# A change to a kernel

A Trainium2 kernel in raw Bass. Each change is traced through the code before it is run; then its result is given, and at the end why.

## The inputs

From the reference program:

~~~python
kernel_name = 'mk_xattn_seq_d2_seqx_r4_0fff61'
~~~

The reference program's inputs, by name, type and shape:

~~~text
x: float32 [16, 256, 512]
ctx_2048: float32 [16, 256, 512]
L0_xattn_w_q: float32 [512, 512]
L0_xattn_w_k: float32 [512, 512]
L0_xattn_w_v: float32 [512, 512]
L0_xattn_w_o: float32 [512, 512]
L0_xattn_alpha: float32 []
L1_xattn_theta_w: float32 [128, 256]
L1_xattn_theta_b: float32 [128]
L1_xattn_phi_w: float32 [128, 256]
L1_xattn_phi_b: float32 [128]
L1_xattn_g_w: float32 [128, 256]
L1_xattn_g_b: float32 [128]
L1_xattn_w_w: float32 [256, 128]
L1_xattn_w_b: float32 [256]
L1_xattn_bn_gamma: float32 [256]
L1_xattn_bn_beta: float32 [256]
L1_xattn_bn_mean: float32 [256]
L1_xattn_bn_var: float32 [256]
~~~

## The kernel

This version passes the check below. Parts that the changes do not touch are left out, as marked.

~~~python
from contextlib import ExitStack
import numpy as np
import concourse.bass as bass
from concourse import mybir
from concourse.alu_op_type import AluOpType as ALU
ACT = mybir.ActivationFunctionType
AX = mybir.AxisListType
F32 = mybir.dt.float32
F32R = mybir.dt.float32r
P = 128
B, L, S, H = 16, 256, 256, 512
CI = 128
PAIRS = B // 2
KH, KL, KS = H // P, L // P, S // P
EPS = 1e-5
IDLE_PRODUCTS = 8
SQUARE = 32
BLOCKS = P // SQUARE
SCALE = float(H) ** -0.5
W_B, GAMMA, BETA, MEAN, VAR, THETA_B, PHI_B, G_B, N_COL = 0, 2, 4, 6, 8, 10, 11, 12, 13
ROW_PHI_B, ROW_GAMMA, ROW_VAR, ROW_ALPHA, N_ROW = 0, CI, CI + L, CI + 2 * L, CI + 2 * L + 1
def two_stage_cross_attention(nc, x, x_t, ctx_n, ctx_t, w_q, w_k, w_v, w_o_t, g_w, phi_n, phi_w_t, theta_w_t,
                              w_w_t, cols, rows, out):
    with ExitStack() as stack:
        def sb(name, shape, dt=F32):
            return stack.enter_context(nc.sbuf_tensor(name, shape, dt))
        def split(name, shape):
            return sb(name + "_hi", shape, F32R), sb(name + "_lo", shape, F32R)
        def sem(name):
            return stack.enter_context(nc.semaphore(name))
# ... lines 31 to 46 left out
        moved = nc.dram_tensor("moved", [2, BLOCKS, BLOCKS, SQUARE, KL * KS * SQUARE], F32).ap()
        gram_moved = nc.dram_tensor("gram_moved", [2, BLOCKS, BLOCKS, SQUARE, KS * KS * SQUARE], F32).ap()
        phi_moved = nc.dram_tensor("phi_moved", [BLOCKS, BLOCKS, SQUARE, 2 * KS * SQUARE], F32).ap()
        u = split("u", [P, 2 * KS, CI])
        t1 = split("t1", [P, 2, L])
        theta = split("theta", [P, 2, H])
        qk = split("qk", [P, KH, H])
        ov = split("ov", [P, KH, H])
        phi_w = split("phi_w", [P, KS, CI])
        theta_w = split("theta_w", [P, KL, CI])
        wg_sides = sb("wg_sides", [P, KS, 2, L], F32R)
        wg = wg_sides[:, :, 0], wg_sides[:, :, 1]
        g_bias = sb("g_bias", [P, CI])
        wg_bias = sb("wg_bias", [P, L])
        gram_raw = sb("gram_raw", [P, 2, KS, S])
        gram = split("gram", [P, KS, 2, S])
        phi_rows = sb("phi_rows", [P, S])
        sum_sides = sb("sum_sides", [P, KS, 2, 2], F32R)
        col = sb("col", [P, N_COL])
        row = sb("row", [P, N_ROW])
        std_col = sb("std_col", [P, KL])
        bn_col = sb("bn_col", [P, KL])
# ... lines 69 to 77 left out
        sums_moved = nc.dram_tensor("sums_moved", [2, P, KS], F32).ap()
        sum_rows = row[:, ROW_GAMMA:ROW_GAMMA + 2 * S].rearrange("p (b s) -> p b s", b=2)
        pT_raw = probs[:].rearrange("p b t (q a) -> p b (t q) a", a=P).rearrange(
            "p b q (x a) -> p b q x a", a=SQUARE)
        setup_raw = blocks[:].rearrange("p b j x a -> p (b j x a)")
        phi_raw = setup_raw[:, 0:KS * CI].rearrange("p (k n) -> p k n", k=KS)
        theta_raw = setup_raw[:, KS * CI:KS * CI + KL * CI].rearrange("p (k n) -> p k n", k=KL)
        setup_rows = probs[:].rearrange("p b t s -> p (b t s)")
        std_row, bn_row = setup_rows[:, 0:L], setup_rows[:, L:2 * L]
        t1_raw = blocks[:, 0].rearrange("p j x a -> p (j x a)").rearrange("p (b l) -> p b l", b=2)
        late_raw = phi_blocks[:].rearrange("p j x a -> p (j x a)")
        g_raw, ww_raw = late_raw[:, 0:S], late_raw[:, S:S + L]
        early_u = [t[:].rearrange("p x n -> p (x n)") for t in u]
        g_parts = [t[:, 0:S] for t in early_u]
        g_bias_parts = [t[:, S:S + CI] for t in early_u]
        ww_parts = [t[:, 0] for t in t1]
        def by_k(t):
            return t.rearrange("p a k n -> p (a k) n")
        def as_k(t):
            return t.rearrange("p b k l -> p (b k l)").rearrange("p (k n) -> p k n", k=KH)
        wk_raw, wq_raw = by_k(xb[:]), as_k(cT_raw[:])
        wv_raw, wo_raw = as_k(xT_raw[:]), by_k(c_raw[:])
        t_flat = t_sides[:].rearrange("p k b h s -> p (k b h s)")
        wk = [t_flat[:, n * KH * H:(n + 1) * KH * H].rearrange("p (k n) -> p k n", k=KH) for n in range(2)]
# ... lines 102 to 104 left out
        banks = stack.enter_context(nc.psum_tensor("bank", [P, 8, 512], F32))
        bank = [banks[:, n] for n in range(8)]
        SCORE_BANK = [slice(0, 2), slice(4, 6)]
        VO_BANK = [[2, 3], [6, 7]]
        PHI_BANK, FIRST_PHI_BANK, FIRST_V_BANK = 2, 6, 7
        DELTA_BANK = [[2, 3], [4, 5]]
        TT_BANK = [2, 4, 0, 7]
        THETA_BANK = [3, 5]
        T1_BANK = slice(4, 6)
        OUT_BANK = [[1, 6], [4, 5]]
        GRAM_BANK = [[0, 1], [6, 7]]
        WG_BANK, WG_BIAS_BANK = 3, 2
        FIRST_T1_BANK = slice(6, 8)
        LAST_T1_BANK = [slice(4, 5), 2]
        LAST_THETA_BANK = [0, 1]
        LAST_OUT_BANK = [[6, 7], slice(4, 6), slice(2, 4)]
        OV_ORDER = [2, 3, 0, 1]
        WEIGHT_HALF = [slice(0, H // 2), slice(H // 2, H)]
        w_loaded = [None] + [sem(f"w_loaded{n}") for n in range(1, 2 * KH)]
        first_lhs_loaded = [sem(f"first_lhs_loaded{n}") for n in range(2)]
        first_rhs_loaded = [sem(f"first_rhs_loaded{n}") for n in range(2)]
        first_rhs_hi = sem("first_w_rhs_hi")
        params_loaded = sem("params_loaded")
        small_w_loaded = sem("small_w_loaded")
# ... lines 129 to 136 left out
        cT_hi, cT_lo = sem("cT_hi_made"), sem("cT_lo_made")
        c_summed = sem("c_summed")
        phi_rows_loaded = sem("phi_rows_loaded")
        sums_stored, sums_loaded = sem("c_sums_stored"), sem("c_sums_loaded")
        sums_weighted = sem("c_sums_weighted")
        sums_hi, sums_lo = sem("c_sums_hi_made"), sem("c_sums_lo_made")
        first_v_done, first_v_opened = sem("first_v_done"), sem("first_v_opened")
        var_made, std_made = sem("var_made"), sem("std_made")
        bn_step, ww_scaled = sem("bn_step"), sem("ww_scaled")
        ones_made = sem("ones_made")
        g_bias_made = sem("g_bias_made")
        wg_factor_hi, wg_factor_lo = sem("wg_factor_hi_made"), sem("wg_factor_lo_made")
        wg_done, wg_hi, wg_lo = sem("wg_done"), sem("wg_hi_made"), sem("wg_lo_made")
        wg_bias_made = sem("wg_bias_made")
        qk_done, qk_hi, qk_lo = sem("qk_done"), sem("qk_hi_made"), sem("qk_lo_made")
        ov_done, ov_hi, ov_lo = sem("ov_done"), sem("ov_hi_made"), sem("ov_lo_made")
        tT_done, tT_hi, tT_lo = sem("tT_done"), sem("tT_hi_made"), sem("tT_lo_made")
        gram_done, cross_copied = sem("gram_done"), sem("gram_cross_copied")
        corner_added, gram_read = sem("gram_corner_added"), sem("gram_read")
        gram_blocks_made = sem("gram_blocks_made")
# ... lines 157 to 179 left out
        def counts(eng, p, per_pair, offsets):
            return {n: per_pair * p + n if isinstance(p, int) else eng.snap(per_pair * p + n) for n in offsets}
        block = stack.enter_context(nc.Block())
        @block.sync
        def _(sp):
            def load_chunk(n, pairs):
                for dst, src, k in pairs:
                    sp.dma_start(dst[:, k, :], src[k * P:(k + 1) * P, :]).then_inc(w_loaded[n], 16)
            def load_xT(p):
                sp.dma_start(xT_raw[:], x_t[p]).then_inc(xT_loaded, 16)
            def load_cT(p):
                sp.dma_start(cT_raw[:], ctx_t[p]).then_inc(cT_loaded, 16)
            def load_c(p):
                sp.dma_start(c_raw[:], ctx_n[p]).then_inc(c_loaded, 16)
            def load_x(p, b):
                sp.dma_start(xb[:, b], x[p, :, b]).then_inc(x_loaded[b], 16)
            def store(p, b):
                sp.dma_start(out[p, :, b], xb[:, b]).then_inc(stored[b], 16)
            def send(scratch, squares, done):
                sp.dma_start(scratch.rearrange("j q i n -> (q i) j n"),
                             squares.rearrange("p j x a -> p j (x a)")).then_inc(done, 16)
            def fetch(dst, scratch, landed):
                for j in range(BLOCKS):
                    sp.dma_start(dst[j * SQUARE:(j + 1) * SQUARE].rearrange("p q x a -> p q (x a)"),
                                 scratch[j].rearrange("q i n -> i q n")).then_inc(landed, 16)
# ... lines 205 to 208 left out
            for k in range(2, KH):
                load_chunk(k, [(wk_raw, w_k, k), (wq_raw, w_q, k)])
            sp.dma_start(col[:], cols).then_inc(params_loaded, 16)
            sp.dma_start(row[:], rows.partition_broadcast(P)).then_inc(params_loaded, 16)
            for k in range(KH):
                load_chunk(KH + k, [(wv_raw, w_v, k), (wo_raw, w_o_t, k)])
            sp.dma_start(phi_raw, phi_w_t.rearrange("(k p) n -> p k n", p=P)).then_inc(small_w_loaded, 16)
            sp.dma_start(theta_raw, theta_w_t.rearrange("(k p) n -> p k n", p=P)).then_inc(small_w_loaded, 16)
            sp.dma_start(ww_raw, w_w_t).then_inc(small_w_loaded, 16)
# ... lines 218 to 241 left out
                def fetch_phi():
                    sp.wait_ge(phi_stored, turned[16])
                    fetch(phi_blocks[:], phi_moved, phi_loaded)
                def next_x(b):
                    sp.wait_ge(stored[b], 16 * p)
                    load_x(p, b)
                def send_squares(b):
                    sp.wait_ge(blocks_made, two[b + 1])
                    send(moved[b], blocks[:, b], blocks_stored[b])
                def fetch_squares(b):
                    sp.wait_ge(blocks_stored[b], turned[16])
                    fetch(pT_raw[:, b], moved[b], pT_loaded[b])
# ... lines 254 to 311 left out
        def _(pe):
            def product(dst, lhsT, rhs, k_tiles):
                for k in range(k_tiles):
                    (ahi, alo), (bhi, blo) = lhsT(k), rhs(k)
                    pe.matmul(dst, ahi, bhi, start=(k == 0), stop=False)
                    pe.matmul(dst, ahi, blo, start=False, stop=False)
                    mm = pe.matmul(dst, alo, bhi, start=False, stop=(k == k_tiles - 1))
                return mm
            def cut(parts, *at):
                return tuple(t[at] for t in parts)
            every = slice(None)
            def tile(n):
                return slice(n * P, (n + 1) * P)
            for _ in range(IDLE_PRODUCTS):
                pe.matmul(bank[7][:], nc.const_aps.tensor(1.0, (P, P), mybir.dt.bfloat16),
                          nc.const_aps.tensor(1.0, (P, H), mybir.dt.bfloat16), start=True, stop=True)
            def first_high_products():
                for n, at in enumerate(WEIGHT_HALF):
                    pe.wait_ge(first_rhs_hi, n + 1)
                    for m in range(KH):
                        if n == 0 and m % 2 == 0:
                            pe.wait_ge(lhs_hi, 1 + m // 2)
                        pe.matmul(bank[m][:, at], wk[0][:, 0, tile(m)], wq[0][:, 0, at], start=(n == 0), stop=False)
            for n, (lhs, rhs, done) in enumerate(((wk, wq, qk_done), (wv, wo, ov_done))):
                for k in range(KH):
                    for a, b in ((0, 0), (0, 1), (1, 0)):
# ... lines 338 to 345 left out
                        for m in range(KH):
                            mm = pe.matmul(bank[KH * n + m][:], lhs[a][:, k, tile(m)], rhs[b][:, k, :],
                                           start=(k == 0 and a == b), stop=(k == KH - 1 and a == 1))
                            if k == KH - 1 and a == 1:
                                mm.then_inc(done, 1)
            def t_tile(m):
                product(bank[TT_BANK[m]][:].rearrange("p (b s) -> p b s", b=2), lambda k: cut(qk, every, k, tile(m)),
                        lambda k: cut(cT, every, k),
                        KH).then_inc(tT_done, 1)
            def high_scores(b, at_k, stop=False):
                for lt in range(KL):
                    for k in at_k:
                        mm = pe.matmul(banks[:, SCORE_BANK[b]][:, lt], xT[0][:, b, k, tile(lt)],
                                       t_sides[:, k, b].rearrange("p h s -> p (h s)"),
                                       start=(k == 0), stop=(stop and k == KH - 1))
                return mm
            def low_scores(b, stop=False):
                for lt in range(KL):
                    for k in range(KH):
                        mm = pe.matmul(banks[:, SCORE_BANK[b]][:, lt, 0:S], xT[1][:, b, k, tile(lt)], tT[0][:, k, b],
                                       start=False, stop=(stop and k == KH - 1))
                return mm
            def values(b, st):
                product(bank[VO_BANK[b][st]][:], lambda k: cut(cT, every, k, b, tile(st)),
                        lambda k: cut(ov, every, k, every), KH).then_inc(vo_done, 1)
            def gram_rows(b, i):
                for k in range(KH):
                    mm = pe.matmul(bank[GRAM_BANK[b][i]][:, i * P:], cT[0][:, k, b, tile(i)],
                                   c_sides[:, k, b].rearrange("p h s -> p (h s)")[:, i * P:],
                                   start=(k == 0), stop=(k == KH - 1))
                mm.then_inc(gram_done, 1)
            def phi_gram(to_bank):
                product(bank[to_bank][:].rearrange("p (b s) -> p b s", b=2), lambda k: cut(phi_w, every, k, every),
                        lambda k: cut(gram, every, k), KS).then_inc(phi_done, 1)
            def first_v():
                pe.wait_ge(sums_lo, 1)
                for k in range(KS):
                    pe.matmul(bank[FIRST_V_BANK][:, 0:4], phi_w[0][:, k], sum_sides[:, k].rearrange("p h b -> p (h b)"),
                              start=(k == 0), stop=False)
                for k in range(KS):
                    mm = pe.matmul(bank[FIRST_V_BANK][:, 0:2], phi_w[1][:, k], sum_sides[:, k, 0], start=False,
                                   stop=(k == KS - 1))
                mm.then_inc(first_v_done, 1)
            def w_g_bias():
                for k in range(KS):
                    product(bank[WG_BANK][:, k * L:(k + 1) * L], lambda _: cut(g_parts, every, tile(k)),
                            lambda _: ww_parts, 1)
                product(bank[WG_BIAS_BANK][:, 0:L], lambda _: g_bias_parts, lambda _: ww_parts, 1).then_inc(wg_done, 1)
            def delta(b, lt):
                product(bank[DELTA_BANK[b][lt]][:], lambda k: cut(pT, every, b, lt * KS + k, every),
                        lambda k: cut(vo, every, b, k, every), KS).then_inc(delta_done, 1)
            def w_g_phi(batches, t1_banks):
                for n, b in enumerate(batches):
                    for k in range(KS):
                        pe.matmul(banks[:, t1_banks][:, n], u[0][:, 2 * b + k],
                                  wg_sides[:, k].rearrange("p h l -> p (h l)"), start=(k == 0), stop=False)
                for n, b in enumerate(batches):
                    for k in range(KS):
                        mm = pe.matmul(banks[:, t1_banks][:, n, 0:L], u[1][:, 2 * b + k], wg[0][:, k],
                                       start=False, stop=(k == KS - 1))
                    mm.then_inc(t1_done, 1)
            def last_w_g_phi():
                product(bank[LAST_T1_BANK[1]][:, 0:L], lambda k: cut(u, every, 2 + k, every),
                        lambda k: cut(wg, every, k, every), KS).then_inc(t1_done, 1)
            def theta_product(dst, b, at, rows_split):
                def x1_row(k):
                    pe.wait_ge(x1_lo, rows_split[k])
                    return cut(x1, every, b, k, at)
                product(dst, lambda k: cut(theta_w, every, k, every), x1_row, KL).then_inc(theta_done, 1)
            def theta_rows(b, rows_split):
                theta_product(bank[THETA_BANK[b]][:], b, every, rows_split)
            def output(b, ct, banks=OUT_BANK):
                product(bank[banks[b][ct]][:], lambda k: cut(t1, every, b, tile(ct)),
                        lambda k: cut(theta, every, b, every), 1).then_inc(out_done, 1)
            def last_theta(half, rows_split):
                theta_product(bank[LAST_THETA_BANK[half]][:, 0:L], 1, slice(half * L, (half + 1) * L), rows_split)
            def last_output(half, ct):
                at = slice(half * L, (half + 1) * L)
                product(banks[:, LAST_OUT_BANK[1 + half]][:, ct, 0:L], lambda k: cut(t1, every, 1, tile(ct)),
                        lambda k: cut(theta, every, 1, at), 1).then_inc(out_done, 1)
            def both_rows(b):
                for i in range(KS):
                    gram_rows(b, i)
# ... lines 429 to 431 left out
            t_tile(0)
            pe.wait_ge(ov_lo, 2)
            both_rows(1)
            pe.wait_ge(ov_lo, KH)
            t_tile(1)
            pe.wait_ge(gram_read, 1)
            t_tile(2)
            pe.wait_ge(gram_read, 2)
            t_tile(3)
            pe.wait_ge(wg_factor_lo, 3)
            pe.wait_ge(tT_lo, 2)
            w_g_bias()
            def pair(p, first=False, last=False):
                two, four = counts(pe, p, 2, [1, 2, 3, 4]), counts(pe, p, 4, [-2, 0, 1, 2, 3, 4, 5, 6])
                pe.wait_ge(tT_lo, four[3])
                pe.wait_ge(xT_lo, two[2])
                if not first:
                    pe.wait_ge(out_made, four[-2])
                high_scores(0, range(KH - 1))
                pe.wait_ge(tT_lo, four[4])
                high_scores(0, [KH - 1])
# ... lines 453 to 455 left out
                low_scores(0, stop=True).then_inc(scores_done, 1)
                low_scores(1)
                high_scores(1, range(1, KH), stop=True).then_inc(scores_done, 1)
                if first:
                    pe.wait_ge(small_lo, 2)
                    pe.wait_ge(gram_lo, 2)
                    phi_gram(FIRST_PHI_BANK)
                    first_v()
                    pe.wait_ge(wg_lo, 1)
                    pe.wait_ge(wg_bias_made, 1)
                else:
                    pe.wait_ge(phi_turned, p + 1)
                for st in range(KS):
                    values(0, st)
                if first:
                    pe.wait_ge(phi_turned, p + 1)
                    pe.wait_ge(v_made, 2)
                else:
                    pe.wait_ge(scores_summed, two[2])
# ... lines 475 to 546 left out
        def _(act):
            def hi(dst, src, made, **more):
                act.activation(dst, src, ACT.Identity, **more).then_inc(made, 1)
            for n, at in enumerate(WEIGHT_HALF):
# ... lines 551 to 559 left out
            def cT_parts(count):
                act.wait_ge(cT_loaded, count)
                for half in range(2):
                    hi(cT[0][:, 2 * half:2 * half + 2], cT_raw[:, 2 * half:2 * half + 2], cT_hi)
            def xT_part(b, count):
                act.wait_ge(xT_loaded, count)
                hi(xT[0][:, b], xT_raw[:, b], xT_hi)
            def c_sums(count):
                act.wait_ge(c_loaded, count)
                for b in range(2):
                    for k in range(KS):
                        act.activation(c_raw[:, b, k], c_raw[:, b, k], ACT.Identity,
                                       accum_out=c_sum[:, b * KS + k:b * KS + k + 1]).then_inc(c_summed, 1)
            def send_sums(count):
                act.wait_ge(c_summed, count)
                act.dma_start(sums_moved.rearrange("b p k -> p b k"),
                              c_sum[:].rearrange("p (b k) -> p b k", b=2)).then_inc(sums_stored, 16)
            def fetch_sums(count):
                act.wait_ge(sums_stored, count)
                act.dma_start(row[:, ROW_GAMMA:ROW_GAMMA + 2 * S],
                              sums_moved.rearrange("b p k -> (b p k)").partition_broadcast(P)).then_inc(sums_loaded, 16)
            def tT_part(m, count):
                act.wait_ge(tT_done, count)
                hi(tT[0][:, m], bank[TT_BANK[m]][:].rearrange("p (b s) -> p b s", b=2), tT_hi)
            def cross_copy(b, i, count):
                act.wait_ge(gram_done, count)
                hi(gram_raw[:, b, i], bank[GRAM_BANK[b][i]][:, S:2 * S], cross_copied)
# ... lines 587 to 589 left out
            cT_parts(16)
            act.wait_ge(small_w_loaded, 64)
            hi(phi_w[0][:], phi_raw, small_hi)
            hi(theta_w[0][:], theta_raw, small_hi)
            hi(g_parts[0], g_raw, wg_factor_hi)
            act.wait_ge(var_made, 2)
            act.activation(std_row, bn_row, ACT.Sqrt).then_inc(std_made, 1)
            act.activation(std_col[:], bn_col[:], ACT.Sqrt).then_inc(std_made, 1)
            act.wait_ge(ov_done, KH)
# ... lines 599 to 604 left out
                xT_part(b, 16)
            for i in range(KS):
                cross_copy(1, i, KS + i + 1)
            c_sums(16)
            act.wait_ge(c_summed, 4)
            hi(sum_sides[:, :, 0], c_sum[:].rearrange("p (b k) -> p k b", b=2), sums_hi)
            tT_part(1, 2)
            act.wait_ge(ww_scaled, 1)
            hi(ww_parts[0], ww_raw, wg_factor_hi)
            act.wait_ge(g_bias_made, 1)
            hi(g_bias_parts[0], g_bias[:], wg_factor_hi)
            for m in range(2, KH):
                tT_part(m, m + 1)
            def gram_part(b, count, pairs_read=None):
                act.wait_ge(gram_made, count)
                if pairs_read is not None:
                    act.wait_ge(phi_done, pairs_read)
                hi(gram[0][:, :, b], gram_raw[:, b], gram_hi)
            act.activation(neg_max[:, 0], std_col[:], ACT.Exp)
            for b in range(2):
                gram_part(b, KS * (b + 1))
            def pair(p, first=False, last=False):
# ... lines 627 to 629 left out
                def low_scores(b):
                    act.wait_ge(scores_done, two[b + 1])
                    if not first:
                        act.wait_ge(pT_lo, two[-1 + b])
                    hi(probs[:, b], banks[:, SCORE_BANK[b], S:2 * S], low_scores_copied)
                def exp(b):
                    act.wait_ge(neg_max_made, two[b + 1])
                    for lt in range(KL):
                        e = act.activation(probs[:, b, lt], probs[:, b, lt], ACT.Exp,
                                           bias=neg_max[:, b, lt:lt + 1], scale=SCALE,
                                           accum_out=row_sum[:, b, lt:lt + 1])
                    e.then_inc(probs_made, 1)
                def vo_part(b, st):
                    if not first:
                        act.wait_ge(delta_done, four[-2 + 2 * b])
                    act.wait_ge(vo_done, four[2 * b + st + 1])
                    hi(vo[0][:, b, st], bank[VO_BANK[b][st]][:], vo_hi)
                def pT_part(b):
                    act.wait_ge(pT_loaded[b], landed[16 * BLOCKS])
                    if not first:
                        act.wait_ge(delta_done, four[2 * b - 2])
                    hi(pT[0][:, b].rearrange("p x (q a) -> p x q a", q=BLOCKS),
                       pT_raw[:, b].rearrange("p q x a -> p x q a"), pT_hi)
                def x1_part(b, lt):
                    if lt == 0 and not first:
                        act.wait_ge(theta_done, two[-1 + b])
                    act.wait_ge(x1_made, four[2 * b + lt + 1])
                    hi(x1[0][:, b, lt], xb[:, b, lt], x1_hi)
                def u_part():
                    act.wait_ge(u_made, four[4])
                    if not first:
                        act.wait_ge(t1_done, two[0])
                    hi(u[0][:].rearrange("p x (q a) -> p x q a", q=BLOCKS),
                       phi_blocks[:].rearrange("p q x a -> p x q a"), u_hi)
                def v_sums():
                    act.wait_ge(sums_weighted, two[0])
                    for b in range(2):
                        act.activation(sum_rows[:, b], sum_rows[:, b], ACT.Identity, bias=phi_bias[:],
                                       accum_out=v[:, b:b + 1]).then_inc(v_made, 1)
                def t1_part(b):
                    act.wait_ge(t1_made, two[b + 1])
                    hi(t1[0][:, b], t1_raw[:, b], t1_hi)
                def theta_part(b):
                    act.wait_ge(theta_done, two[b + 1])
                    if not first:
                        act.wait_ge(out_done, four[2 * b - 2])
                    hi(theta[0][:, b], bank[THETA_BANK[b]][:], theta_hi, bias=col[:, THETA_B:THETA_B + 1])
                def add_out_bias(b, lt):
                    act.wait_ge(x1_lo, four[2 * b + lt + 1])
                    hi(xb[:, b, lt], xb[:, b, lt], bias_added, bias=out_bias[:, lt:lt + 1])
# ... lines 680 to 700 left out
                    act.dma_start(out[p, :, 0, 1], xb[:, 0, 1]).then_inc(tile_stored, 16)
                    act.wait_ge(out_made, four[4])
                    act.dma_start(out[p, :, 1, 0, L:H], xb[:, 1, 0, L:H]).then_inc(tile_stored, 16)
                low_scores(0)
                if not first:
                    v_sums()
                if first:
                    act.wait_ge(wg_done, 1)
                    hi(wg[0][:], bank[WG_BANK][:].rearrange("p (k l) -> p k l", k=KS), wg_hi)
                    hi(wg_bias[:], bank[WG_BIAS_BANK][:, 0:L], wg_bias_made)
                exp(0)
                low_scores(1)
                if not first:
                    u_part()
                exp(1)
                vo_part(0, 0)
                if first:
                    xT_part(0, loads[32])
                vo_part(0, 1)
# ... lines 720 to 758 left out
                    xT_part(1, loads[32])
                theta_part(1)
                if not first:
                    act.wait_ge(v_made, two[2])
                    fetch_sums(loads[16])
                for b in range(2):
                    gram_part(b, four[4 + KS * (b + 1)], pairs_done[1])
                if first:
                    act.wait_ge(bn_step, 9)
                    fetch_sums(loads[16])
                tT_part(2, four[7])
                tT_part(3, four[8])
            pair(0, first=True)
            with act.Fori(1, PAIRS - 1) as p:
                pair(p)
            pair(PAIRS - 1, last=True)
        @block.vector
        def _(dve):
            def lo(parts, hi_made, count, at, src, made):
                dve.wait_ge(hi_made, count)
                dve.tensor_tensor(parts[1][at], src, parts[0][at].bitcast(F32), ALU.subtract).then_inc(made, 1)
# ... lines 780 to 793 left out
            def cT_part(half, reached):
                at = (every, slice(2 * half, 2 * half + 2))
                lo(cT, cT_hi, reached, at, cT_raw[at], cT_lo)
            def xT_part(b, count):
                lo(xT, xT_hi, count, (every, b), xT_raw[:, b], xT_lo)
            def tT_part(m, count):
                lo(tT, tT_hi, count, (every, m), bank[TT_BANK[m]][:].rearrange("p (b s) -> p b s", b=2), tT_lo)
            def gram_squares(b, copied, corner):
                upper, lower = (bank[n][:] for n in GRAM_BANK[b])
                dve.wait_ge(cross_copied, copied[0])
                dve.tensor_tensor(gram_raw[:, b, 0, P:S], upper[:, P:S], gram_raw[:, b, 0, P:S],
                                  ALU.add).then_inc(corner_added, 1)
                dve.wait_ge(cross_copied, copied[1])
                dve.wait_ge(corner_added, corner)
                for i in range(KS):
                    t = dve.transpose(
                        gram_blocks[:, b, :, i * KS:(i + 1) * KS].rearrange("p j k a -> p k j a"),
                        gram_raw[:, b, i].rearrange("p (k j i) -> p k j i", k=KS, i=SQUARE))
                t.then_inc(gram_blocks_made, 1)
                dve.wait_ge(gram_blocks_made, corner)
                dve.tensor_tensor(gram_raw[:, b, 0, 0:P], upper[:, 0:P], gram_raw[:, b, 0, 0:P], ALU.add)
                dve.tensor_tensor(gram_raw[:, b, 1, P:S], lower[:, P:S], gram_raw[:, b, 1, P:S],
                                  ALU.add).then_inc(gram_read, 1)
            dve.wait_ge(params_loaded, 32)
            dve.tensor_scalar(bn_row, row[:, ROW_VAR:ROW_VAR + L], EPS, None, ALU.add).then_inc(var_made, 1)
            dve.tensor_scalar(bn_col[:], col[:, VAR:VAR + KL], EPS, None, ALU.add).then_inc(var_made, 1)
            for m in range(KH):
                lo(qk, qk_hi, m + 1, (every, m), bank[m][:], qk_lo)
            for half in range(2):
                cT_part(half, half + 1)
            lo(phi_w, small_hi, 1, (every,), phi_raw, small_lo)
            lo(theta_w, small_hi, 2, (every,), theta_raw, small_lo)
            dve.wait_ge(ones_made, 1)
            dve.tensor_scalar(g_bias[:], g_bias[:], col[:, G_B:G_B + 1], None, ALU.mult).then_inc(g_bias_made, 1)
            dve.tensor_scalar(phi_bias[:], col[:, PHI_B:PHI_B + 1], float(H) / S, None, ALU.mult).then_inc(bn_step, 1)
            dve.tensor_scalar(phi_h[:], col[:, PHI_B:PHI_B + 1], float(H), None, ALU.mult).then_inc(bn_step, 1)
            dve.wait_ge(std_made, 2)
            dve.reciprocal(bn_row, std_row).then_inc(bn_step, 1)
            dve.reciprocal(bn_col[:], std_col[:]).then_inc(bn_step, 1)
            for n, m in enumerate(OV_ORDER):
                dve.wait_ge(ov_hi, n + 1)
                dve.scalar_tensor_tensor(out=ov[1][:, m, :], in0=bank[KH + m][:], scalar=row[:, ROW_ALPHA:ROW_ALPHA + 1],
                                         in1=ov[0][:, m, :].bitcast(F32), op0=ALU.mult,
                                         op1=ALU.subtract).then_inc(ov_lo, 1)
            gram_squares(0, [1, 2], 1)
            tT_part(0, 1)
            for b in range(2):
                xT_part(b, b + 1)
            gram_squares(1, [3, 4], 2)
            tT_part(1, 2)
            dve.wait_ge(bn_step, 4)
            dve.scalar_tensor_tensor(out=bn_row, in0=bn_row, scalar=1.0 / H, in1=row[:, ROW_GAMMA:ROW_GAMMA + L],
                                     op0=ALU.mult, op1=ALU.mult).then_inc(bn_step, 1)
            dve.tensor_tensor(bn_col[:], bn_col[:], col[:, GAMMA:GAMMA + KL], ALU.mult).then_inc(bn_step, 1)
            dve.tensor_tensor(out_bias[:], col[:, W_B:W_B + KL], col[:, MEAN:MEAN + KL], ALU.subtract).then_inc(bn_step, 1)
            dve.wait_ge(bn_step, 7)
            dve.tensor_tensor(ww_raw, ww_raw, bn_row, ALU.mult).then_inc(ww_scaled, 1)
            dve.tensor_tensor(out_bias[:], out_bias[:], bn_col[:], ALU.mult).then_inc(bn_step, 1)
            dve.wait_ge(bn_step, 8)
            dve.tensor_tensor(out_bias[:], out_bias[:], col[:, BETA:BETA + KL], ALU.add).then_inc(bn_step, 1)
            dve.wait_ge(bn_step, 9)
            dve.wait_ge(sums_hi, 1)
            dve.tensor_tensor(sum_sides[:, :, 1], c_sum[:].rearrange("p (b k) -> p k b", b=2),
                              sum_sides[:, :, 0].bitcast(F32), ALU.subtract).then_inc(sums_lo, 1)
            lo(g_parts, wg_factor_hi, 1, every, g_raw, wg_factor_lo)
            lo(ww_parts, wg_factor_hi, 2, every, ww_raw, wg_factor_lo)
            dve.wait_ge(g_bias_made, 1)
            lo(g_bias_parts, wg_factor_hi, 3, every, g_bias[:], wg_factor_lo)
            for m in range(2, KH):
                tT_part(m, m + 1)
            def gram_close(b, landed, read):
                dve.wait_ge(gram_loaded[b], landed)
                dve.wait_ge(gram_read, read)
                turned = gram_blocks[:, b].rearrange("p q (i k) a -> p k i q a", i=KS)
                for k in range(KS):
                    whole = gram_raw[:, b, k].rearrange("p (i q a) -> p i q a", i=KS, q=BLOCKS)
                    dve.tensor_tensor(whole, whole, turned[:, k], ALU.add).then_inc(gram_made, 1)
            def gram_part(b, count):
                lo(gram, gram_hi, count, (every, every, b), gram_raw[:, b], gram_lo)
            dve.wait_ge(phi_rows_loaded, 16)
            def weigh_sums(landed):
                dve.wait_ge(sums_loaded, landed)
                for b in range(2):
                    dve.tensor_tensor(sum_rows[:, b], sum_rows[:, b], phi_rows[:], ALU.mult).then_inc(sums_weighted, 1)
            for b in range(2):
                gram_close(b, 16 * BLOCKS, b + 1)
                gram_part(b, b + 1)
            def pair(p, first=False, last=False):
# ... lines 882 to 885 left out
                def row_maxima(b):
                    dve.wait_ge(low_scores_copied, two[b + 1])
                    dve.tensor_tensor(probs[:, b], banks[:, SCORE_BANK[b], 0:S], probs[:, b],
                                      ALU.add).then_inc(scores_summed, 1)
                    dve.wait_ge(scores_summed, two[b + 1])
                    dve.tensor_reduce(row_max[:, b], probs[:, b], AX.X, ALU.max).then_inc(max_made, 1)
                    dve.wait_ge(max_made, two[b + 1])
                    dve.tensor_scalar(neg_max[:, b], row_max[:, b], -SCALE, None, ALU.mult).then_inc(neg_max_made, 1)
                def turn_squares(b):
                    dve.wait_ge(probs_made, two[b + 1])
                    if not first:
                        dve.wait_ge(blocks_stored[b], loads[0])
                    dve.transpose(blocks[:, b].rearrange("p j x a -> p x j a"),
                                  probs[:, b].rearrange("p t (k j i) -> p (t k) j i", k=KS, i=SQUARE)
                                  ).then_inc(blocks_made, 1)
                def invert_sums(b):
                    dve.wait_ge(probs_made, two[b + 1])
                    dve.reciprocal(inv_sum[:, b], row_sum[:, b]).then_inc(inv_sum_made, 1)
                def vo_part(b, st):
                    lo(vo, vo_hi, four[2 * b + st + 1], (every, b, st), bank[VO_BANK[b][st]][:], vo_lo)
                def pT_part(b):
                    dve.wait_ge(pT_hi, two[b + 1])
                    dve.tensor_tensor(pT[1][:, b].rearrange("p x (q a) -> p x q a", q=BLOCKS),
                                      pT_raw[:, b].rearrange("p q x a -> p x q a"),
                                      pT[0][:, b].rearrange("p x (q a) -> p x q a", q=BLOCKS).bitcast(F32),
                                      ALU.subtract).then_inc(pT_lo, 1)
                def phi_squares(count, from_bank):
                    dve.wait_ge(phi_done, count)
                    dve.transpose(phi_blocks[:].rearrange("p j x a -> p x j a"),
                                  bank[from_bank][:].rearrange("p (x j i) -> p x j i", x=2 * KS, i=SQUARE)
                                  ).then_inc(phi_turned, 1)
                def u_rows():
                    dve.wait_ge(phi_loaded, landed[16 * BLOCKS])
                    phi_b = row[:, ROW_PHI_B:ROW_PHI_B + CI].rearrange("p (q a) -> p q a", q=BLOCKS)
                    for b in range(2):
                        for k in range(KS):
                            at = phi_blocks[:, :, b * KS + k]
                            dve.scalar_tensor_tensor(out=at, in0=phi_b, scalar=c_sum[:, b * KS + k:b * KS + k + 1], in1=at,
                                                     op0=ALU.mult, op1=ALU.add).then_inc(u_made, 1)
                def u_part():
                    dve.wait_ge(u_hi, p + 1)
                    dve.tensor_tensor(u[1][:].rearrange("p x (q a) -> p x q a", q=BLOCKS),
                                      phi_blocks[:].rearrange("p q x a -> p x q a"),
                                      u[0][:].rearrange("p x (q a) -> p x q a", q=BLOCKS).bitcast(F32),
                                      ALU.subtract).then_inc(u_lo, 1)
                def x1_row(b, lt):
                    if lt == 0:
                        dve.wait_ge(x_loaded[b], loads[16])
                        dve.wait_ge(inv_sum_made, two[b + 1])
                    dve.wait_ge(delta_done, four[2 * b + lt + 1])
                    dve.scalar_tensor_tensor(out=xb[:, b, lt], in0=bank[DELTA_BANK[b][lt]][:],
                                             scalar=inv_sum[:, b, lt:lt + 1], in1=xb[:, b, lt],
                                             op0=ALU.mult, op1=ALU.add).then_inc(x1_made, 1)
                def x1_rows(b):
                    for lt in range(KL):
                        x1_row(b, lt)
                def x1_part(b, lt):
                    lo(x1, x1_hi, four[2 * b + lt + 1], (every, b, lt), xb[:, b, lt], x1_lo)
                def t1_rows(batches, t1_banks):
                    for n, b in enumerate(batches):
                        dve.wait_ge(t1_done, two[b + 1])
                        dve.wait_ge(v_made, two[b + 1])
                        dve.scalar_tensor_tensor(out=t1_raw[:, b], in0=wg_bias[:], scalar=v[:, b:b + 1],
                                                 in1=banks[:, t1_banks][:, n, 0:L], op0=ALU.mult,
                                                 op1=ALU.add).then_inc(t1_opened, 1)
                    at = slice(batches[0], batches[-1] + 1)
                    dve.wait_ge(t1_opened, two[batches[-1] + 1])
                    dve.tensor_tensor(t1_raw[:, at], banks[:, t1_banks, L:2 * L], t1_raw[:, at],
                                      ALU.add).then_inc(t1_made, len(batches))
                def last_t1_rows():
                    dve.wait_ge(t1_done, two[2])
                    dve.wait_ge(v_made, two[2])
                    dve.scalar_tensor_tensor(out=t1_raw[:, 1], in0=wg_bias[:], scalar=v[:, 1:2],
                                             in1=bank[LAST_T1_BANK[1]][:, 0:L], op0=ALU.mult,
                                             op1=ALU.add).then_inc(t1_made, 1)
                def t1_part(b):
                    lo(t1, t1_hi, two[b + 1], (every, b), t1_raw[:, b], t1_lo)
                def theta_part(b):
                    dve.wait_ge(theta_hi, two[b + 1])
                    dve.scalar_tensor_tensor(out=theta[1][:, b], in0=bank[THETA_BANK[b]][:],
                                             scalar=col[:, THETA_B:THETA_B + 1], in1=theta[0][:, b].bitcast(F32),
                                             op0=ALU.add, op1=ALU.subtract).then_inc(theta_lo, 1)
                def out_rows(b, ct):
                    dve.wait_ge(out_done, four[2 * b + ct + 1])
                    dve.scalar_tensor_tensor(out=xb[:, b, ct], in0=bank[OUT_BANK[b][ct]][:],
                                             scalar=out_bias[:, ct:ct + 1], in1=xb[:, b, ct],
                                             op0=ALU.add, op1=ALU.add).then_inc(out_made, 1)
                def close_last():
# ... lines 974 to 998 left out
                    for ct in range(KL):
                        dve.wait_ge(bias_added, 1 + ct)
                        dve.wait_ge(out_done, four[1 + ct])
                        dve.tensor_tensor(xb[:, 0, ct], bank[LAST_OUT_BANK[0][ct]][:], xb[:, 0, ct],
                                          ALU.add).then_inc(out_made, 1)
                    dve.wait_ge(bias_added, 2 * KL)
                    for half, at in enumerate(halves):
                        dve.wait_ge(out_done, four[4 + 2 * half])
                        dve.tensor_tensor(xb[:, 1, :, at], banks[:, LAST_OUT_BANK[1 + half], 0:L], xb[:, 1, :, at],
                                          ALU.add).then_inc(out_made, 1)
                if not first:
                    weigh_sums(loads[0])
# ... lines 1011 to 1017 left out
                if first:
                    phi_squares(1, FIRST_PHI_BANK)
                    dve.wait_ge(first_v_done, 1)
                    dve.tensor_scalar(v[:], bank[FIRST_V_BANK][:, 0:2], phi_h[:], None, ALU.add).then_inc(first_v_opened, 1)
                    dve.wait_ge(first_v_opened, 1)
                    dve.tensor_tensor(v[:], bank[FIRST_V_BANK][:, 2:4], v[:], ALU.add).then_inc(v_made, 2)
                else:
                    u_part()
# ... lines 1026 to 1047 left out
                vo_part(1, 1)
                if first:
                    u_rows()
                for half in range(2):
                    cT_part(half, two[3 + half])
                    if first and half == 0:
                        u_part()
                x1_rows(0)
                if first:
                    dve.wait_ge(wg_bias_made, 1)
                    t1_rows([0, 1], FIRST_T1_BANK)
                for lt in range(KL):
                    x1_part(0, lt)
                if first:
                    t1_part(0)
                    t1_part(1)
                x1_rows(1)
                gram_squares(0, [four[5], four[7]], two[3])
                gram_squares(1, [four[6], four[8]], two[4])
# ... lines 1067 to 1084 left out
                phi_squares(pairs_done[2], PHI_BANK)
                out_rows(1, 0)
                out_rows(1, 1)
            pair(0, first=True)
            with dve.Fori(1, PAIRS - 1) as p:
                pair(p)
            pair(PAIRS - 1, last=True)
        @block.gpsimd
        def _(pool):
            pool.memset(g_bias[:], 1.0).then_inc(ones_made, 1)
def kernel(**inputs):
    import concourse.bacc as bacc
    from concourse.bass_utils import run_bass_kernel_spmd
    a = {n: np.asarray(v) for n, v in inputs.items()}
    def pairs(t, rows_of):
        t = t.reshape(PAIRS, 2, rows_of, P, t.shape[-1])
        return t.transpose(0, 3, 1, 2, 4)
    x, ctx = a["x"], a["ctx_2048"]
    l1 = "L1_xattn_"
    per_channel = [a[l1 + n].reshape(KL, P).T for n in ("w_b", "bn_gamma", "bn_beta", "bn_mean", "bn_var")]
    arrays = {
        "x": pairs(x, KL),
        "x_t": pairs(x.transpose(0, 2, 1), KH),
        "ctx_n": pairs(ctx, KS),
        "ctx_t": pairs(ctx.transpose(0, 2, 1), KH).transpose(0, 1, 3, 2, 4),
        "w_q": a["L0_xattn_w_q"],
        "w_k": a["L0_xattn_w_k"],
        "w_v": a["L0_xattn_w_v"],
        "w_o_t": a["L0_xattn_w_o"].T,
        "g_w": a[l1 + "g_w"],
        "phi_n": a[l1 + "phi_w"].reshape(CI, KS, P).transpose(0, 2, 1).reshape(CI, S),
        "phi_w_t": a[l1 + "phi_w"].T,
        "theta_w_t": a[l1 + "theta_w"].T,
        "w_w_t": a[l1 + "w_w"].T,
        "cols": np.concatenate(per_channel + [a[l1 + n].reshape(CI, 1) for n in ("theta_b", "phi_b", "g_b")],
                               axis=1),
        "rows": np.concatenate([a[l1 + "phi_b"], a[l1 + "bn_gamma"], a[l1 + "bn_var"],
                                a["L0_xattn_alpha"].reshape(1)]),
    }
    arrays = {n: np.ascontiguousarray(v) for n, v in arrays.items()}
    nc = bacc.Bacc("TRN2", target_bir_lowering=False, num_devices=1)
    args = {n: nc.dram_tensor(n, v.shape, F32, kind="ExternalInput").ap() for n, v in arrays.items()}
    out = nc.dram_tensor("out", (PAIRS, P, 2, KL, H), F32, kind="ExternalOutput").ap()
    two_stage_cross_attention(nc, out=out, **args)
    got = run_bass_kernel_spmd(nc, [arrays], core_ids=[0]).results[0]["out"]
    return got.transpose(0, 2, 3, 1, 4).reshape(B, L, H)
~~~

## The check

Each version is built for the chip and then run in the instruction-level simulator with its race detector on. The run must end, and the outputs must be finite and agree with the reference within bounds. A version can fail by a data race, a semaphore race, a deadlock, NaN or inf, wrong values, a read of memory that it has not written, or a refusal by the build. The simulator fills memory that was never written with NaN and refuses most reads of bytes that still belong to an earlier tile.

## Change 1, to the kernel above

~~~diff
--- before.py
+++ after.py
@@ -56,7 +56,6 @@
         theta_w = split("theta_w", [P, KL, CI])
         wg_sides = sb("wg_sides", [P, KS, 2, L], F32R)
         wg = wg_sides[:, :, 0], wg_sides[:, :, 1]
-        g_bias = sb("g_bias", [P, CI])
         wg_bias = sb("wg_bias", [P, L])
         gram_raw = sb("gram_raw", [P, 2, KS, S])
         gram = split("gram", [P, KS, 2, S])
@@ -84,12 +83,12 @@
         theta_raw = setup_raw[:, KS * CI:KS * CI + KL * CI].rearrange("p (k n) -> p k n", k=KL)
         setup_rows = probs[:].rearrange("p b t s -> p (b t s)")
         std_row, bn_row = setup_rows[:, 0:L], setup_rows[:, L:2 * L]
+        bn_scale = row[:, ROW_GAMMA:ROW_GAMMA + L]
         t1_raw = blocks[:, 0].rearrange("p j x a -> p (j x a)").rearrange("p (b l) -> p b l", b=2)
         late_raw = phi_blocks[:].rearrange("p j x a -> p (j x a)")
         g_raw, ww_raw = late_raw[:, 0:S], late_raw[:, S:S + L]
         early_u = [t[:].rearrange("p x n -> p (x n)") for t in u]
         g_parts = [t[:, 0:S] for t in early_u]
-        g_bias_parts = [t[:, S:S + CI] for t in early_u]
         ww_parts = [t[:, 0] for t in t1]
         def by_k(t):
             return t.rearrange("p a k n -> p (a k) n")
@@ -113,7 +112,7 @@
         T1_BANK = slice(4, 6)
         OUT_BANK = [[1, 6], [4, 5]]
         GRAM_BANK = [[0, 1], [6, 7]]
-        WG_BANK, WG_BIAS_BANK = 3, 2
+        WG_BANK = 3
         FIRST_T1_BANK = slice(6, 8)
         LAST_T1_BANK = [slice(4, 5), 2]
         LAST_THETA_BANK = [0, 1]
@@ -143,8 +142,7 @@
         first_v_done, first_v_opened = sem("first_v_done"), sem("first_v_opened")
         var_made, std_made = sem("var_made"), sem("std_made")
         bn_step, ww_scaled = sem("bn_step"), sem("ww_scaled")
-        ones_made = sem("ones_made")
-        g_bias_made = sem("g_bias_made")
+        ww_biased, bias_reduced = sem("ww_biased"), sem("bias_reduced")
         wg_factor_hi, wg_factor_lo = sem("wg_factor_hi_made"), sem("wg_factor_lo_made")
         wg_done, wg_hi, wg_lo = sem("wg_done"), sem("wg_hi_made"), sem("wg_lo_made")
         wg_bias_made = sem("wg_bias_made")
@@ -386,11 +384,11 @@
                     mm = pe.matmul(bank[FIRST_V_BANK][:, 0:2], phi_w[1][:, k], sum_sides[:, k, 0], start=False,
                                    stop=(k == KS - 1))
                 mm.then_inc(first_v_done, 1)
-            def w_g_bias():
+            def combine_w_g():
                 for k in range(KS):
-                    product(bank[WG_BANK][:, k * L:(k + 1) * L], lambda _: cut(g_parts, every, tile(k)),
-                            lambda _: ww_parts, 1)
-                product(bank[WG_BIAS_BANK][:, 0:L], lambda _: g_bias_parts, lambda _: ww_parts, 1).then_inc(wg_done, 1)
+                    mm = product(bank[WG_BANK][:, k * L:(k + 1) * L], lambda _: cut(g_parts, every, tile(k)),
+                                 lambda _: ww_parts, 1)
+                mm.then_inc(wg_done, 1)
             def delta(b, lt):
                 product(bank[DELTA_BANK[b][lt]][:], lambda k: cut(pT, every, b, lt * KS + k, every),
                         lambda k: cut(vo, every, b, k, every), KS).then_inc(delta_done, 1)
@@ -438,9 +436,9 @@
             t_tile(2)
             pe.wait_ge(gram_read, 2)
             t_tile(3)
-            pe.wait_ge(wg_factor_lo, 3)
+            pe.wait_ge(wg_factor_lo, 2)
             pe.wait_ge(tT_lo, 2)
-            w_g_bias()
+            combine_w_g()
             def pair(p, first=False, last=False):
                 two, four = counts(pe, p, 2, [1, 2, 3, 4]), counts(pe, p, 4, [-2, 0, 1, 2, 3, 4, 5, 6])
                 pe.wait_ge(tT_lo, four[3])
@@ -462,7 +460,6 @@
                     phi_gram(FIRST_PHI_BANK)
                     first_v()
                     pe.wait_ge(wg_lo, 1)
-                    pe.wait_ge(wg_bias_made, 1)
                 else:
                     pe.wait_ge(phi_turned, p + 1)
                 for st in range(KS):
@@ -611,8 +608,6 @@
             tT_part(1, 2)
             act.wait_ge(ww_scaled, 1)
             hi(ww_parts[0], ww_raw, wg_factor_hi)
-            act.wait_ge(g_bias_made, 1)
-            hi(g_bias_parts[0], g_bias[:], wg_factor_hi)
             for m in range(2, KH):
                 tT_part(m, m + 1)
             def gram_part(b, count, pairs_read=None):
@@ -707,7 +702,6 @@
                 if first:
                     act.wait_ge(wg_done, 1)
                     hi(wg[0][:], bank[WG_BANK][:].rearrange("p (k l) -> p k l", k=KS), wg_hi)
-                    hi(wg_bias[:], bank[WG_BIAS_BANK][:, 0:L], wg_bias_made)
                 exp(0)
                 low_scores(1)
                 if not first:
@@ -765,6 +759,7 @@
                     gram_part(b, four[4 + KS * (b + 1)], pairs_done[1])
                 if first:
                     act.wait_ge(bn_step, 9)
+                    act.wait_ge(wg_bias_made, 1)
                     fetch_sums(loads[16])
                 tT_part(2, four[7])
                 tT_part(3, four[8])
@@ -823,8 +818,6 @@
                 cT_part(half, half + 1)
             lo(phi_w, small_hi, 1, (every,), phi_raw, small_lo)
             lo(theta_w, small_hi, 2, (every,), theta_raw, small_lo)
-            dve.wait_ge(ones_made, 1)
-            dve.tensor_scalar(g_bias[:], g_bias[:], col[:, G_B:G_B + 1], None, ALU.mult).then_inc(g_bias_made, 1)
             dve.tensor_scalar(phi_bias[:], col[:, PHI_B:PHI_B + 1], float(H) / S, None, ALU.mult).then_inc(bn_step, 1)
             dve.tensor_scalar(phi_h[:], col[:, PHI_B:PHI_B + 1], float(H), None, ALU.mult).then_inc(bn_step, 1)
             dve.wait_ge(std_made, 2)
@@ -842,12 +835,13 @@
             gram_squares(1, [3, 4], 2)
             tT_part(1, 2)
             dve.wait_ge(bn_step, 4)
-            dve.scalar_tensor_tensor(out=bn_row, in0=bn_row, scalar=1.0 / H, in1=row[:, ROW_GAMMA:ROW_GAMMA + L],
+            dve.scalar_tensor_tensor(out=bn_scale, in0=bn_row, scalar=1.0 / H, in1=bn_scale,
                                      op0=ALU.mult, op1=ALU.mult).then_inc(bn_step, 1)
             dve.tensor_tensor(bn_col[:], bn_col[:], col[:, GAMMA:GAMMA + KL], ALU.mult).then_inc(bn_step, 1)
             dve.tensor_tensor(out_bias[:], col[:, W_B:W_B + KL], col[:, MEAN:MEAN + KL], ALU.subtract).then_inc(bn_step, 1)
             dve.wait_ge(bn_step, 7)
-            dve.tensor_tensor(ww_raw, ww_raw, bn_row, ALU.mult).then_inc(ww_scaled, 1)
+            dve.wait_ge(ww_biased, 1)
+            dve.tensor_tensor(ww_raw, ww_raw, bn_scale, ALU.mult).then_inc(ww_scaled, 1)
             dve.tensor_tensor(out_bias[:], out_bias[:], bn_col[:], ALU.mult).then_inc(bn_step, 1)
             dve.wait_ge(bn_step, 8)
             dve.tensor_tensor(out_bias[:], out_bias[:], col[:, BETA:BETA + KL], ALU.add).then_inc(bn_step, 1)
@@ -857,8 +851,6 @@
                               sum_sides[:, :, 0].bitcast(F32), ALU.subtract).then_inc(sums_lo, 1)
             lo(g_parts, wg_factor_hi, 1, every, g_raw, wg_factor_lo)
             lo(ww_parts, wg_factor_hi, 2, every, ww_raw, wg_factor_lo)
-            dve.wait_ge(g_bias_made, 1)
-            lo(g_bias_parts, wg_factor_hi, 3, every, g_bias[:], wg_factor_lo)
             for m in range(2, KH):
                 tT_part(m, m + 1)
             def gram_close(b, landed, read):
@@ -1054,6 +1046,8 @@
                         u_part()
                 x1_rows(0)
                 if first:
+                    dve.wait_ge(bias_reduced, 1)
+                    dve.tensor_tensor(wg_bias[:], wg_bias[:], bn_scale, ALU.mult).then_inc(wg_bias_made, 1)
                     dve.wait_ge(wg_bias_made, 1)
                     t1_rows([0, 1], FIRST_T1_BANK)
                 for lt in range(KL):
@@ -1091,7 +1085,11 @@
             pair(PAIRS - 1, last=True)
         @block.gpsimd
         def _(pool):
-            pool.memset(g_bias[:], 1.0).then_inc(ones_made, 1)
+            pool.wait_ge(params_loaded, 32)
+            pool.wait_ge(small_w_loaded, 64)
+            pool.tensor_scalar(wg_bias[:], ww_raw, col[:, G_B:G_B + 1], None, ALU.mult).then_inc(ww_biased, 1)
+            pool.wait_ge(ww_biased, 1)
+            pool.partition_all_reduce(wg_bias[:], wg_bias[:], P, bass.bass_isa.ReduceOp.add).then_inc(bias_reduced, 1)
 def kernel(**inputs):
     import concourse.bacc as bacc
     from concourse.bass_utils import run_bass_kernel_spmd
~~~

### Trace

1. The hunks, in order.
 - `g_bias` ([P, CI], 512 bytes per partition) goes.
 - `bn_scale = row[:, ROW_GAMMA:ROW_GAMMA + L]` is a new name for row columns 128 to 383. `g_bias_parts` goes.
 - `WG_BIAS_BANK` (bank 2) goes.
 - Semaphores `ones_made` and `g_bias_made` go. `ww_biased` and `bias_reduced` come.
 - `w_g_bias` becomes `combine_w_g`, without the bias product. `wg_done` now rides on the last k=1 matmul into bank 3.
 - The PE wait `wg_factor_lo` goes from 3 to 2. The PE wait on `wg_bias_made` goes.
 - ACT: the split of `g_bias` and the copy from bank 2 into `wg_bias` go. A wait on `wg_bias_made` is placed before the first `fetch_sums`.
 - DVE: the making of `g_bias` goes, the batch-norm row now lands in `bn_scale`, a `ww_biased` wait stands before `ww_raw` is scaled, the low part of `g_bias` goes, and an in-place multiply of `wg_bias` by `bn_scale` is added in pair 0.
 - Pool: the memset is replaced by two waits, a `tensor_scalar`, a self-wait and a `partition_all_reduce`.

2. Is the arithmetic the same? Before, `g_bias[c, m] = g_b[c]`, and the product over partitions gave `out[m, l] = sum_c g_b[c] * ww[c, l] * s[l]`, with s = gamma / (H * std). Now Pool forms `g_b[c] * ww[c, l]` from the unscaled `ww_raw`, the all-reduce leaves `sum_c` in every partition, and DVE multiplies by s[l]. `row` is loaded with `partition_broadcast(P)`, and `std_row` and `bn_row` derive from it, so s is equal in all partitions. The factor s[l] does not depend on c and comes out of the sum. The factor 1/H is applied once, in `bn_scale`. The results agree, in fp32.

3. Does Pool read data that has landed? `col` and `row` each add 16 to `params_loaded`, which makes 32. The printed loads on `small_w_loaded` are phi, theta and ww, 48 in all. The target 64 also appears in ACT's `act.wait_ge(small_w_loaded, 64)`, after which ACT reads `g_raw`; the fourth load (g_w) is in a left-out part. At 64 the three printed loads can only be complete if the total is four, which the kernel's weight arguments fit. `ww_raw` is therefore present. `G_B` is 12 and `N_COL` is 13, so the column is in range.

4. Can DVE overwrite `ww_raw` while Pool reads it? DVE has `dve.wait_ge(ww_biased, 1)` before `dve.tensor_tensor(ww_raw, ww_raw, bn_scale, ALU.mult)`. The increment rides on Pool's `tensor_scalar` itself, which completes when all eight cores have read and written. The later rewriting of `phi_blocks` by `phi_squares` comes behind that same DVE wait. Ordered.

5. Pool to Pool. The all-reduce reads partitions that other cores wrote. The Trainium skill's GPSIMD page warns that successive Pool instructions are no barrier between cores and asks for a wait on the producer's semaphore. `pool.wait_ge(ww_biased, 1)` is that wait.
 Is the all-reduce legal in place? Both operands are `wg_bias`, SBUF, fp32, [128, 256], with 128 channels; no PSUM is involved. The Trainium skill does not say how the instruction orders its reads and writes when they coincide. A reduction needs all its input for a column before it can give that column's result, so a column-wise scheme does not harm itself. Some risk remains in the call form and in this point. The `tensor_scalar` has one tensor input and one [P, 1] scalar, which is ordinary.

6. `bn_step` counts. `phi_bias` 1, `phi_h` 2, the reciprocals 3 and 4, `bn_scale` 5, `bn_col` 6, `out_bias` 7, 8 and 9. The waits at 4, 7, 8 and 9 are unchanged. The `bn_scale` instruction reads `bn_row` after `bn_step` 4 and gamma in place with the same access pattern for input and output, so each element is read before its own write. Its result is read by `ww_raw` after the wait at 7.

7. Lifetime of `bn_row` in `probs`. Its last read is now increment 5, earlier than before. ACT first writes `probs` in pair 0 after `ww_scaled`, which follows `bn_step` 7. Closed.

8. Lifetime of `bn_scale`. It must live until the DVE multiply in pair 0. `fetch_sums` writes row columns 128 to 639, which contain it. ACT issues the first fetch at the end of pair 0, after `act.wait_ge(bn_step, 9)` and `act.wait_ge(wg_bias_made, 1)`. `wg_bias_made` is incremented only by the multiply that reads `bn_scale`, so the DMA starts after that read. Other writers of the region: `weigh_sums` runs only when not first, and `v_sums` likewise. `ROW_ALPHA` is column 640, outside. Closed.

9. Can that ACT wait deadlock? ACT stands after `theta_part(1)`, which waits for `theta_done` 2. PE's theta products wait for `x1_lo`, which DVE makes by `x1_part` after `x1_rows(0)` and `t1_rows`; the multiply precedes `t1_rows` and `x1_part` on DVE. The multiply needs `bias_reduced`, which Pool gives after load waits and its own `ww_biased` only. DVE's earlier wait for `ww_biased` likewise depends on loads alone. No cycle.

10. `wg_bias` ordering. Pool writes it twice, and DVE waits `bias_reduced` 1 for the second. DVE then multiplies in place and waits `wg_bias_made` 1 before `t1_rows` reads it as `in0`, so the same-engine read after write is guarded. Later pairs only read it. No other reader comes before pair 0's `t1_rows`, and the ACT writer is gone.

11. PE counts. `wg_factor_hi` now reaches 2 (g, ww) and DVE waits 1 and 2. `wg_factor_lo` reaches 2 and PE waits 2. With the old 3 it would have hung; it was changed.
 `wg_done`: matmuls complete in program order, so the increment on the k=1 half covers the k=0 half. The second `start=True` in bank 3 clears bits of a finished group whose data stays. `mm` is assigned, since `product` returns it.

12. The removed `pe.wait_ge(wg_bias_made, 1)` protected bank 2 from `values(0, 0)` while ACT copied the bias out. No bias is in bank 2 now. Does another reader of bank 2 remain? Only T tile 0, and PE waited `tT_lo` 2 before `combine_w_g` and `tT_lo` 4 in pair 0. Bank 3, read for `wg`, is held by `pe.wait_ge(wg_lo, 1)`; the DVE lines making it are left out, but the wait stays. The removed wait also implied ACT had passed `wg_hi`; `wg_lo` implies this too.

13. Removed names. `ones_made`, `g_bias_made`, `g_bias_parts` and `WG_BIAS_BANK` have no surviving use in the printed lines. Columns S to S+CI of `u` were only scratch before `u_part` writes the whole of `u`. SBUF use falls by 512 bytes per partition.

14. Weighing. Every new read has a producer and a wait, and every overwritten region has its readers ordered first. The riskiest new access is the late read of `bn_scale` against the DMA of `fetch_sums`, closed by `act.wait_ge(wg_bias_made, 1)`. What remains is whether the build and simulator accept the in-place `partition_all_reduce`; nothing printed speaks against it. The forecast is a pass.

Verdict before the run: it passes the check (chance of passing: 87 in 100).

### Result

The version passed the check. It also gave the right result on a Trainium2 chip.

## Why change 1 passed

A near version read memory that it had not written, or went out of bounds:

~~~text
RuntimeError: Attempt to read data for sbuf tensor g_bias (id: 39) accessed memory that's uninitialized
~~~

From that version to this one (the hunks that bear on the fault; 9 others are left out):

~~~diff
--- before.py
+++ after.py
@@ -57,5 +57,4 @@
         wg_sides = sb("wg_sides", [P, KS, 2, L], F32R)
         wg = wg_sides[:, :, 0], wg_sides[:, :, 1]
-        g_bias = sb("g_bias", [P, CI])
         wg_bias = sb("wg_bias", [P, L])
         gram_raw = sb("gram_raw", [P, 2, KS, S])
@@ -90,5 +90,4 @@
         early_u = [t[:].rearrange("p x n -> p (x n)") for t in u]
         g_parts = [t[:, 0:S] for t in early_u]
-        g_bias_parts = [t[:, S:S + CI] for t in early_u]
         ww_parts = [t[:, 0] for t in t1]
         def by_k(t):
@@ -144,6 +143,5 @@
         var_made, std_made = sem("var_made"), sem("std_made")
         bn_step, ww_scaled = sem("bn_step"), sem("ww_scaled")
-        ones_made = sem("ones_made")
-        g_bias_made = sem("g_bias_made")
+        ww_biased, bias_reduced = sem("ww_biased"), sem("bias_reduced")
         wg_factor_hi, wg_factor_lo = sem("wg_factor_hi_made"), sem("wg_factor_lo_made")
         wg_done, wg_hi, wg_lo = sem("wg_done"), sem("wg_hi_made"), sem("wg_lo_made")
@@ -612,6 +609,4 @@
             act.wait_ge(ww_scaled, 1)
             hi(ww_parts[0], ww_raw, wg_factor_hi)
-            act.wait_ge(g_bias_made, 1)
-            hi(g_bias_parts[0], g_bias[:], wg_factor_hi)
             for m in range(2, KH):
                 tT_part(m, m + 1)
@@ -824,6 +819,4 @@
             lo(phi_w, small_hi, 1, (every,), phi_raw, small_lo)
             lo(theta_w, small_hi, 2, (every,), theta_raw, small_lo)
-            dve.wait_ge(ones_made, 1)
-            dve.tensor_scalar(g_bias[:], g_bias[:], col[:, G_B:G_B + 1], None, ALU.mult).then_inc(g_bias_made, 1)
             dve.tensor_scalar(phi_bias[:], col[:, PHI_B:PHI_B + 1], float(H) / S, None, ALU.mult).then_inc(bn_step, 1)
             dve.tensor_scalar(phi_h[:], col[:, PHI_B:PHI_B + 1], float(H), None, ALU.mult).then_inc(bn_step, 1)
@@ -858,6 +852,4 @@
             lo(g_parts, wg_factor_hi, 1, every, g_raw, wg_factor_lo)
             lo(ww_parts, wg_factor_hi, 2, every, ww_raw, wg_factor_lo)
-            dve.wait_ge(g_bias_made, 1)
-            lo(g_bias_parts, wg_factor_hi, 3, every, g_bias[:], wg_factor_lo)
             for m in range(2, KH):
                 tT_part(m, m + 1)
@@ -1092,9 +1086,9 @@
         @block.gpsimd
         def _(pool):
+            pool.wait_ge(params_loaded, 32)
             pool.wait_ge(small_w_loaded, 64)
-            pool.wait_ge(params_loaded, 32)
-            pool.tensor_scalar(wg_bias[:], ww_raw, col[:, G_B:G_B + 1], None, ALU.mult).then_inc(ones_made, 1)
-            pool.wait_ge(ones_made, 1)
-            pool.partition_all_reduce(wg_bias[:], wg_bias[:], P, bass.bass_isa.ReduceOp.add).then_inc(ones_made, 1)
+            pool.tensor_scalar(wg_bias[:], ww_raw, col[:, G_B:G_B + 1], None, ALU.mult).then_inc(ww_biased, 1)
+            pool.wait_ge(ww_biased, 1)
+            pool.partition_all_reduce(wg_bias[:], wg_bias[:], P, bass.bass_isa.ReduceOp.add).then_inc(bias_reduced, 1)
 def kernel(**inputs):
     import concourse.bacc as bacc
~~~

The new bias path can break most easily where the old one is taken apart. The removed `pool.memset(g_bias[:], 1.0).then_inc(ones_made, 1)` was the only printed writer that filled `g_bias` before its first read.

In the near version Pool no longer wrote `g_bias`, yet its first `tensor_scalar` still raised `ones_made`. DVE's `dve.wait_ge(ones_made, 1)` was therefore met, and `dve.tensor_scalar(g_bias[:], g_bias[:], col[:, G_B:G_B + 1], ...)` read bytes that nothing had written. The message names that tensor, `g_bias`; the instruction is likely this one, the first printed reader. The rule comes from the check and the message: a read such as this one of never-written SBUF fails.

The passing version deletes the allocation, the DVE multiply, both splits and the bias product, so no printed reader is left. The new path has its own semaphores. `pool.wait_ge(ww_biased, 1)` orders the all-reduce after its producer, as the Trainium skill's GPSIMD page requires between Q7 cores. `dve.wait_ge(ww_biased, 1)` keeps `ww_raw` unscaled until Pool has read it. `dve.wait_ge(bias_reduced, 1)` precedes the in-place multiply, and `act.wait_ge(wg_bias_made, 1)` keeps `fetch_sums` from overwriting `bn_scale` early. No run shown here tests these waits one by one.

The trace in hindsight. The forecast was right. Step 13 closes the near version's fault: "no surviving use in the printed lines". Steps 4, 5, 8 and 10 close the ordering risks.

Step 7 is false in "ACT first writes `probs` in pair 0": ACT earlier writes `std_row`, columns 0 to 255 of `probs`, by its Sqrt.

Step 3's fourth load rested on left-out lines. The result settles in the simulator and on the chip that the in-place `partition_all_reduce` gives the right result.

To carry over. When a buffer's initializer is replaced by a new computation, list every remaining reader of the old buffer, and check that a reused semaphore does not release such a reader without the write it stood for.
